# A change to a kernel

A Trainium2 kernel in Tile. Each change is traced through the code before it is run; then its result is given, and at the end why.

## The inputs

From the reference program:

~~~python
kernel_name = 'mk_adj_resnorm_d2_adj_512_7a4ee6'
def setup_inputs(seed: int = 0):
    np.random.seed(seed)
    _w = jnp.asarray
    def _rec_inputs():
        import jax
        import jax.numpy as jnp
        _gk = jax.random.key(seed)
        x = -0.0002928 + 1 * jax.random.normal(jax.random.fold_in(_gk, 1), (128, 128, 512), jnp.float32)
        _a = jax.random.bernoulli(jax.random.fold_in(_gk, 2), 0.125, (128, 128))
        _af = _a.astype(jnp.float32)
        adj = _af
        return x, adj
    x, adj = _rec_inputs()
    def _L0_gnn_setup():
        import jax, jax.numpy as jnp
        import numpy as np
        B, N, D, H = (4, 2048, 512, 8)
        HD = D // H
        key = jax.random.key(seed)
        ks = jax.random.split(key, 10)
        x = jax.random.normal(ks[0], (B, N, D), dtype=jnp.float32)
        adj = (jax.random.uniform(ks[1], (N, N)) < 0.1).astype(jnp.float32)
        s = 1.0 / np.sqrt(D)
        Wq = jax.random.normal(ks[2], (D, D), dtype=jnp.float32) * s
        Wk = jax.random.normal(ks[3], (D, D), dtype=jnp.float32) * s
        Wv = jax.random.normal(ks[4], (D, D), dtype=jnp.float32) * s
        Wo = jax.random.normal(ks[5], (D, D), dtype=jnp.float32) * s
        bq = jnp.zeros((D,), jnp.float32)
        bk = jnp.zeros((D,), jnp.float32)
        bv = jnp.zeros((D,), jnp.float32)
        bo = jnp.zeros((D,), jnp.float32)
        return {'x': x, 'adj': adj, 'Wq': Wq, 'bq': bq, 'Wk': Wk, 'bk': bk, 'Wv': Wv, 'bv': bv, 'Wo': Wo, 'bo': bo}
    _L0_gnn_all = _L0_gnn_setup()
    _L0_gnn_in = {k: v for k, v in _L0_gnn_all.items() if k in ('Wq', 'bq', 'Wk', 'bk', 'Wv', 'bv', 'Wo', 'bo', )}
    del _L0_gnn_all
    def _L1_gnn_setup():
        import jax, jax.numpy as jnp
        import numpy as np
        ALPHA = 0.2
        key = jax.random.key(seed)
        k0, k1, k2, k3 = jax.random.split(key, 4)
        B, N, C, F = (64, 1024, 512, 512)
        x = jax.random.normal(k0, (B, N, C), dtype=jnp.float32)
        W = jax.random.normal(k1, (C, F), dtype=jnp.float32) * (1.414 / np.sqrt(C + F))
        a = jax.random.normal(k2, (2 * F, 1), dtype=jnp.float32) * (1.414 / np.sqrt(2 * F + 1))
        beta = jnp.ones((1,), dtype=jnp.float32)
        mask = (jax.random.uniform(k3, (N, N)) < 0.3).astype(jnp.float32)
        return {'x': x, 'W': W, 'a': a, 'beta': beta, 'mask': mask}
    _L1_gnn_all = _L1_gnn_setup()
    _L1_gnn_in = {k: v for k, v in _L1_gnn_all.items() if k in ('W', 'a', 'beta', )}
    del _L1_gnn_all
    return {
        "x": x,
        "adj": adj,
        "L0_gnn_Wq": _L0_gnn_in["Wq"],
        "L0_gnn_bq": _L0_gnn_in["bq"],
        "L0_gnn_Wk": _L0_gnn_in["Wk"],
        "L0_gnn_bk": _L0_gnn_in["bk"],
        "L0_gnn_Wv": _L0_gnn_in["Wv"],
        "L0_gnn_bv": _L0_gnn_in["bv"],
        "L0_gnn_Wo": _L0_gnn_in["Wo"],
        "L0_gnn_bo": _L0_gnn_in["bo"],
        "L1_gnn_W": _L1_gnn_in["W"],
        "L1_gnn_a": _L1_gnn_in["a"],
        "L1_gnn_beta": _L1_gnn_in["beta"],
    }
~~~

## The kernel

This version passes the check below.

~~~python
from contextlib import ExitStack
import concourse.bass as bass
import concourse.tile as tile
from concourse import mybir
from concourse.masks import make_identity
from concourse._compat import with_exitstack
F32 = mybir.dt.float32
AF = mybir.ActivationFunctionType
ALU = mybir.AluOpType
AX = mybir.AxisListType
P = 128
Q = 32
EPS = 1e-5
ALPHA = 0.2
NEG = 1000000000.0
@with_exitstack
def gnn_two_layers(
    ctx: ExitStack,
    tc: tile.TileContext,
    x: bass.AP,
    adj: bass.AP,
    wq: bass.AP,
    bq: bass.AP,
    wk: bass.AP,
    bk: bass.AP,
    wv: bass.AP,
    bv: bass.AP,
    wo: bass.AP,
    bo: bass.AP,
    w1: bass.AP,
    a1: bass.AP,
    beta: bass.AP,
    out: bass.AP,
):
    nc = tc.nc
    B, N, D = x.shape
    H = 8
    HD = D // H
    NC = D // P
    HP = H // 2
    G = 2
    NG = B // G
    HF = D // 2
    SCALE = 1.0 / HD**0.5
    assert N == P and NC == 2 * G and HP == NC
    cpool = ctx.enter_context(tc.tile_pool(name="const", bufs=1))
    grp = ctx.enter_context(tc.tile_pool(name="grp", bufs=2))
    wk2 = ctx.enter_context(tc.tile_pool(name="wk2", bufs=2))
    st = ctx.enter_context(tc.tile_pool(name="st", bufs=3))
    ps_mm = ctx.enter_context(tc.tile_pool(name="ps_mm", bufs=4, space=bass.MemoryType.PSUM))
    ps_tr = ctx.enter_context(tc.tile_pool(name="ps_tr", bufs=2, space=bass.MemoryType.PSUM))
    ps_sc = ctx.enter_context(tc.tile_pool(name="ps_sc", bufs=1, space=bass.MemoryType.PSUM))
    def load_blocks(g):
        t = grp.tile([P, G, 4, P], F32, tag="xb", name=f"xblk_{g}", bufs=3)
        for a in range(4):
            nc.sync.dma_start(
                out=t[a * Q : (a + 1) * Q].rearrange("r t b d -> r (t b) d"),
                in_=x[g * G : (g + 1) * G, :, a * P : (a + 1) * P].rearrange(
                    "t (b r) d -> r (t b) d", r=Q
                ),
            )
        return t
    def load_x(b):
        t = wk2.tile([P, D], F32, tag="x", name=f"x_{b}", bufs=5)
        nc.sync.dma_start(out=t, in_=x[b])
        return t
    def turned(name):
        return cpool.tile([P, NC, D], F32, tag=name, name=name)
    def load_turned(t, src, cols):
        for a in range(4):
            nc.sync.dma_start(
                out=t[a * Q : (a + 1) * Q, :, cols],
                in_=src[a * P : (a + 1) * P, cols].rearrange("(m c) f -> c m f", c=Q),
            )
    def broadcast(pool, src, n, name):
        t = pool.tile([P, n], F32, tag=name, name=name)
        nc.scalar.dma_start(out=t, in_=src.rearrange("(o n) -> o n", o=1).broadcast_to([P, n]))
        return t
    def column(src, name):
        t = cpool.tile([P, NC], F32, tag=name, name=name)
        nc.scalar.dma_start(out=t, in_=src.rearrange("(c p) -> p c", p=P))
        return t
    wv_sb, wq_sb, wk_sb = turned("wv_sb"), turned("wq_sb"), turned("wk_sb")
    xblk = {0: load_blocks(0)}
    for half in range(2):
        cols = slice(half * HF, (half + 1) * HF)
        load_turned(wq_sb, wq, cols)
        load_turned(wk_sb, wk, cols)
        if half == 0:
            bq_c = column(bq, "bq_c")
            bk_c = column(bk, "bk_c")
    load_turned(wv_sb, wv, slice(0, D))
    adj_sb = cpool.tile([P, N], F32, tag="adj_sb", name="adj_sb")
    nc.scalar.dma_start(out=adj_sb, in_=adj)
    xblk[1] = load_blocks(1)
    xn = {0: load_x(0)}
    bo_b = broadcast(cpool, bo, D, "bo_b")
    bv_c = column(bv, "bv_c")
    beta_b = broadcast(cpool, beta, 1, "beta_b")
    a_b = broadcast(grp, a1.rearrange("f o -> (f o)"), 2 * D, "xb0")
    wo_sb = cpool.tile([P, NC, D], F32, tag="wo_sb", name="wo_sb")
    nc.sync.dma_start(out=wo_sb, in_=wo.rearrange("(c p) f -> p c f", p=P))
    w1_sb = cpool.tile([P, NC, D], F32, tag="w1_sb", name="w1_sb")
    nc.sync.dma_start(out=w1_sb, in_=w1.rearrange("(c p) f -> p c f", p=P))
    ident = cpool.tile([P, P], F32, tag="ident", name="ident")
    make_identity(nc, ident)
    mhalf = cpool.tile([P, 1], F32, tag="mhalf", name="mhalf")
    nc.gpsimd.memset(mhalf, -0.5)
    amask = cpool.tile([P, N], F32, tag="amask", name="amask")
    nc.vector.tensor_scalar(amask, adj_sb, 1.0, NEG, ALU.subtract, ALU.mult)
    beta_i = cpool.tile([P, P], F32, tag="beta_i", name="beta_i")
    nc.vector.tensor_scalar(beta_i, ident, beta_b, None, ALU.mult)
    wa_row = [cpool.tile([P, D], F32, tag=f"wa_row{j}", name=f"wa_row{j}") for j in range(2)]
    wa_col = cpool.tile([P, 2, NC], F32, tag="wa_col", name="wa_col")
    def wa_columns():
        for j in range(2):
            for c in range(NC):
                t = wk2.tile([P, D], F32, tag="u", name=f"wa_t_{j}_{c}")
                nc.vector.scalar_tensor_tensor(
                    t, w1_sb[:, c, :], 1.0, a_b[:, j * D : (j + 1) * D], ALU.mult, ALU.mult,
                    accum_out=wa_col[:, j, c : c + 1],
                )
    def wa_rows():
        for j in range(2):
            pt = ps_tr.tile([P, NC, P], F32, tag="tr", name=f"pwa_{j}")
            for c in range(NC):
                nc.tensor.transpose(
                    pt[:, c, :], wa_col[:, j, c : c + 1].broadcast_to([P, P]), ident
                )
            mean = st.tile([P, 1], F32, tag="wm", name=f"wa_mean_{j}")
            row = wa_row[j]
            nc.vector.tensor_copy(row, pt.rearrange("p c n -> p (c n)"))
            nc.vector.reduce_sum(mean, row, axis=AX.X)
            nc.vector.tensor_scalar(mean, mean, 1.0 / D, None, ALU.mult)
            nc.vector.tensor_scalar(row, row, mean, None, ALU.subtract)
    xT, qT, kT, vb = {}, {}, {}, {}
    def turn_x(g, t):
        if t == 0:
            xT[g] = grp.tile([P, NC, G * N], F32, tag="xT", name=f"xT_{g}")
        nc.vector.transpose(
            xT[g][:, :, t * N : (t + 1) * N].rearrange("p m (b r) -> p b m r", r=Q),
            xblk[g][:, t].rearrange("p b (m c) -> p b m c", c=Q),
        )
    def stage_a_v(b):
        g, i = divmod(b, G)
        pv = ps_mm.tile([P, D], F32, tag="mm", name=f"pv_{b}")
        for c in range(NC):
            nc.tensor.matmul(
                pv, xT[g][:, c, i * N : (i + 1) * N], wv_sb[:, c, :],
                start=(c == 0), stop=(c == NC - 1),
            )
        t = wk2.tile([P, D], F32, tag="v", name=f"v_{b}", bufs=3)
        nc.scalar.copy(t, pv)
        vb[b] = t
    def stage_a_qk(g, i, w_sb, b_c, tiles, name):
        if i == 0:
            tiles[g] = grp.tile([P, NC, G * N], F32, tag=name, name=f"{name}_{g}")
        pq = ps_mm.tile([P, 2, G * N], F32, tag="mm", name=f"p{name}_{g}_{i}")
        for k in range(2):
            m = 2 * i + k
            for c in range(NC):
                nc.tensor.matmul(
                    pq[:, k, :], w_sb[:, c, m * P : (m + 1) * P], xT[g][:, c, :],
                    start=(c == 0), stop=(c == NC - 1),
                )
        dst = tiles[g][:, 2 * i : 2 * i + 2, :]
        bias = b_c[:, 2 * i : 2 * i + 2]
        nc.vector.tensor_tensor(
            dst, pq, bias.rearrange("p (m o) -> p m o", o=1).broadcast_to([P, 2, G * N]), ALU.add
        )
    attn, xr = {}, {}
    def stage_b_scores(b):
        g, i = divmod(b, G)
        psc = ps_sc.tile([P, 2, HP, N], F32, tag="sc", name=f"psc_{b}")
        rows = slice(i * N, (i + 1) * N)
        for m in range(HP):
            for j in range(2):
                feats = slice(j * HD, (j + 1) * HD)
                nc.tensor.matmul(
                    psc[:, j, m, :], qT[g][feats, m, rows], kT[g][feats, m, rows],
                    start=True, stop=True,
                )
        return psc
    def stage_b_softmax(b, psc):
        s = wk2.tile([P, H, N], F32, tag="s", name=f"s_{b}")
        nc.vector.scalar_tensor_tensor(
            s, psc.rearrange("p j m n -> p (j m) n"), SCALE,
            amask.rearrange("p (o n) -> p o n", o=1).broadcast_to([P, H, N]),
            ALU.mult, ALU.add,
        )
        nmax = st.tile([P, H], F32, tag="nmax", name=f"nmax_{b}")
        nc.vector.tensor_reduce(nmax, s, AX.X, ALU.max, negate=True)
        rsum = st.tile([P, H], F32, tag="rsum", name=f"rsum_{b}")
        for h in range(H):
            nc.scalar.activation(
                s[:, h, :], s[:, h, :], AF.Exp, bias=nmax[:, h : h + 1],
                accum_out=rsum[:, h : h + 1],
            )
        rinv = st.tile([P, H], F32, tag="rinv", name=f"rinv_{b}")
        nc.vector.reciprocal(rinv, rsum)
        nc.gpsimd.tensor_tensor(
            s, s, rinv.rearrange("p (h o) -> p h o", o=1).broadcast_to([P, H, N]), ALU.mult
        )
        attn[b] = s
        r = wk2.tile([P, D], F32, tag="xr", name=f"xr_{b}", bufs=2)
        nc.gpsimd.tensor_tensor(r, xn.pop(b), bo_b, ALU.add)
        xr[b] = r
    attnT, oT, x1 = {}, {}, {}
    def stage_c_transpose(b, half):
        if half == 0:
            attnT[b] = wk2.tile([P, H, N], F32, tag="attnT", name=f"attnT_{b}")
        pt = ps_tr.tile([P, HP, N], F32, tag="tr", name=f"pat_{b}_{half}")
        for m in range(HP):
            nc.tensor.transpose(pt[:, m, :], attn[b][:, half * HP + m, :], ident)
        dst = attnT[b][:, half * HP : (half + 1) * HP, :]
        if half == 0:
            nc.scalar.copy(dst, pt)
        else:
            nc.vector.tensor_copy(dst, pt)
            del attn[b]
    def stage_c_av(b):
        po = ps_mm.tile([P, NC, N], F32, tag="mm", name=f"po_{b}")
        for m in range(HP):
            for j in range(2):
                h = 2 * m + j
                nc.tensor.matmul(
                    po[j * HD : (j + 1) * HD, m, :],
                    vb[b][:, h * HD : (h + 1) * HD],
                    attnT[b][:, j * HP + m, :],
                    start=True, stop=True,
                )
        t = wk2.tile([P, NC, N], F32, tag="oT", name=f"oT_{b}")
        nc.vector.tensor_tensor(
            t, po, bv_c.rearrange("p (m o) -> p m o", o=1).broadcast_to([P, NC, N]), ALU.add
        )
        oT[b] = t
        del attnT[b], vb[b]
    def rstd_of(src, name):
        stats = st.tile([P, nc.vector.BN_STATS_DIM], F32, tag="stats", name=f"stats_{name}")
        nc.vector.bn_stats(stats, src)
        mv = st.tile([P, nc.vector.BN_AGGR_DIM], F32, tag="mv", name=f"mv_{name}")
        nc.vector.bn_aggr(mv, stats)
        ve = st.tile([P, 1], F32, tag="ve", name=f"ve_{name}")
        nc.vector.tensor_scalar(ve, mv[:, 1:2], EPS, None, ALU.add)
        rstd = st.tile([P, 1], F32, tag="rstd", name=f"rstd_{name}")
        nc.gpsimd.tensor_tensor(rstd, ve, mhalf, ALU.pow)
        return mv, rstd
    def stage_c_out(b):
        pw = ps_mm.tile([P, D], F32, tag="mm", name=f"pw_{b}")
        for c in range(NC):
            nc.tensor.matmul(
                pw, oT[b][:, c, :], wo_sb[:, c, :], start=(c == 0), stop=(c == NC - 1)
            )
        y = wk2.tile([P, D], F32, tag="y", name=f"y_{b}")
        nc.vector.tensor_tensor(y, pw, xr[b], ALU.add)
        mv, rstd = rstd_of(y, f"c{b}")
        s12 = st.tile([P, 2], F32, tag="s12", name=f"s12_{b}")
        for j in (1, 0):
            z = wk2.tile([P, D], F32, tag="u", name=f"ya_{b}_{j}")
            nc.vector.scalar_tensor_tensor(
                z, y, 1.0, wa_row[j], ALU.mult, ALU.mult, accum_out=s12[:, j : j + 1]
            )
        nc.vector.tensor_scalar(s12, s12, rstd, None, ALU.mult)
        att[b] = s12
        t = wk2.tile([P, D], F32, tag="x1", name=f"x1_{b}", bufs=4)
        nc.vector.tensor_scalar(t, y, mv[:, 0:1], rstd, ALU.subtract, ALU.mult)
        x1[b] = t
        del oT[b], xr[b]
    att, zT = {}, {}
    def stage_d_softmax(b):
        s12 = att.pop(b)
        s1 = s12[:, 0:1]
        pb = ps_tr.tile([P, N], F32, tag="tr", name=f"pb_{b}")
        nc.tensor.transpose(pb, s12[:, 1:2].broadcast_to([P, P]), ident)
        v = wk2.tile([P, N], F32, tag="ev", name=f"ev_{b}")
        nc.vector.scalar_tensor_tensor(v, pb, s1, adj_sb, ALU.add, ALU.mult)
        e = wk2.tile([P, N], F32, tag="ee", name=f"ee_{b}")
        nc.vector.scalar_tensor_tensor(e, v, ALPHA, v, ALU.mult, ALU.max)
        nmax = st.tile([P, 1], F32, tag="emax", name=f"emax_{b}")
        nc.vector.tensor_reduce(nmax, e, AX.X, ALU.max, negate=True)
        rsum = st.tile([P, 1], F32, tag="esum", name=f"esum_{b}")
        nc.scalar.activation(e, e, AF.Exp, bias=nmax, accum_out=rsum)
        rinv = st.tile([P, 1], F32, tag="einv", name=f"einv_{b}")
        nc.vector.reciprocal(rinv, rsum)
        t = wk2.tile([P, N], F32, tag="att", name=f"att_{b}")
        nc.vector.scalar_tensor_tensor(t, e, rinv, beta_i, ALU.mult, ALU.add)
        att[b] = t
    def stage_f_transpose(b):
        pt = ps_tr.tile([P, N], F32, tag="tr", name=f"pat1_{b}")
        nc.tensor.transpose(pt, att.pop(b), ident)
        t = wk2.tile([P, N], F32, tag="attT1", name=f"attT1_{b}")
        nc.vector.tensor_copy(t, pt)
        att[b] = t
    def stage_f_aggregate(b):
        pz = ps_mm.tile([P, NC, N], F32, tag="mm", name=f"pz_{b}")
        t = att.pop(b)
        for c in range(NC):
            nc.tensor.matmul(
                pz[:, c, :], x1[b][:, c * P : (c + 1) * P], t, start=True, stop=True
            )
        zT[b] = wk2.tile([P, NC, N], F32, tag="zT", name=f"zT_{b}")
        nc.scalar.copy(zT[b], pz)
    def stage_f_out(b):
        py = ps_mm.tile([P, D], F32, tag="mm", name=f"py_{b}")
        z = zT.pop(b)
        for c in range(NC):
            nc.tensor.matmul(
                py, z[:, c, :], w1_sb[:, c, :], start=(c == 0), stop=(c == NC - 1)
            )
        ex = wk2.tile([P, D], F32, tag="ex", name=f"ex_{b}")
        nc.scalar.activation(ex, py, AF.Exp)
        u = wk2.tile([P, D], F32, tag="u", name=f"u_{b}")
        nc.vector.scalar_tensor_tensor(u, py, 0.0, x1.pop(b), ALU.max, ALU.add)
        nc.vector.scalar_tensor_tensor(u, ex, 1.0, u, ALU.min, ALU.add)
        mv, rstd = rstd_of(u, f"f{b}")
        nmr = st.tile([P, 1], F32, tag="nmr", name=f"nmr_{b}")
        nc.vector.scalar_tensor_tensor(nmr, mv[:, 0:1], -1.0, rstd, ALU.mult, ALU.mult)
        o = wk2.tile([P, D], F32, tag="o", name=f"o_{b}")
        nc.scalar.activation(o, u, AF.Identity, bias=nmr, scale=rstd)
        nc.sync.dma_start(out=out[b], in_=o)
    def step(b):
        g, i = divmod(b + 1, G)
        a, s = g < NG, 0 <= b < B
        c, d = 0 <= b - 1 < B, 0 <= b - 2 < B
        if i == 0 and g + 2 < NG:
            xblk[g + 2] = load_blocks(g + 2)
        if b >= 0 and b + 1 < B:
            xn[b + 1] = load_x(b + 1)
        if a:
            stage_a_qk(g, i, wq_sb, bq_c, qT, "qT")
        if d:
            stage_d_softmax(b - 2)
        if c:
            stage_c_transpose(b - 1, 0)
        if a:
            stage_a_qk(g, i, wk_sb, bk_c, kT, "kT")
        if g + 1 < NG:
            turn_x(g + 1, i)
        if c:
            stage_c_transpose(b - 1, 1)
        if d:
            stage_f_transpose(b - 2)
        if c:
            stage_c_av(b - 1)
        if s:
            psc = stage_b_scores(b)
        if d:
            stage_f_aggregate(b - 2)
        if s:
            stage_b_softmax(b, psc)
            stage_a_v(b)
        if b == 0:
            wa_columns()
        if b == 1:
            wa_rows()
        if c:
            stage_c_out(b - 1)
        if d:
            stage_f_out(b - 2)
    with tc.manual_schedule(engines={mybir.EngineType.PE}):
        for t in range(G):
            turn_x(0, t)
        for b in range(-1, B + 2):
            step(b)
_INS = [
    "x", "adj", "L0_gnn_Wq", "L0_gnn_bq", "L0_gnn_Wk", "L0_gnn_bk", "L0_gnn_Wv", "L0_gnn_bv",
    "L0_gnn_Wo", "L0_gnn_bo", "L1_gnn_W", "L1_gnn_a", "L1_gnn_beta",
]
_OUTS = [((128, 128, 512), "float32")]
def kernel(**inputs):
    import numpy as _np
    import concourse.bacc as _bacc
    import concourse.tile as _tile
    from concourse import mybir as _mybir
    from concourse.bass_utils import run_bass_kernel_spmd as _run
    nc = _bacc.Bacc("TRN2", target_bir_lowering=False, num_devices=1)
    arrays, args = {}, []
    for name in _INS:
        a = _np.ascontiguousarray(inputs[name])
        arrays[f"in_{name}_dram"] = a
        args.append(nc.dram_tensor(f"in_{name}_dram", a.shape, _mybir.dt.from_np(a.dtype), kind="ExternalInput").ap())
    for i, (shape, dtype) in enumerate(_OUTS):
        dt = _mybir.dt.from_np(_np.dtype(dtype))
        args.append(nc.dram_tensor(f"out_{i}_dram", shape, dt, kind="ExternalOutput").ap())
    with _tile.TileContext(nc) as tc:
        gnn_two_layers(tc, *args)
    r = _run(nc, [arrays], core_ids=[0])
    got = tuple(r.results[0][f"out_{i}_dram"] for i in range(len(_OUTS)))
    return got[0]
~~~

## The check

Each version is built for the chip and then run in the instruction-level simulator with its race detector on. The run must end, and the outputs must be finite and agree with the reference within bounds. A version can fail by a data race, a semaphore race, a deadlock, NaN or inf, wrong values, a read of memory that it has not written, or a refusal by the build. The simulator fills memory that was never written with NaN and refuses most reads of bytes that still belong to an earlier tile. Tile gives a tile its slot at its first write; tiles of one tag take their slots in the order in which the code first writes them, while other ready work may be reordered; a deadlock over slots is found when the kernel is built.

## Change 1, to the kernel above

~~~diff
--- before.py
+++ after.py
@@ -13,6 +13,7 @@
 EPS = 1e-5
 ALPHA = 0.2
 NEG = 1000000000.0
+STEP = 41.0
 @with_exitstack
 def gnn_two_layers(
     ctx: ExitStack,
@@ -48,10 +49,10 @@
     wk2 = ctx.enter_context(tc.tile_pool(name="wk2", bufs=2))
     st = ctx.enter_context(tc.tile_pool(name="st", bufs=3))
     ps_mm = ctx.enter_context(tc.tile_pool(name="ps_mm", bufs=4, space=bass.MemoryType.PSUM))
-    ps_tr = ctx.enter_context(tc.tile_pool(name="ps_tr", bufs=2, space=bass.MemoryType.PSUM))
-    ps_sc = ctx.enter_context(tc.tile_pool(name="ps_sc", bufs=1, space=bass.MemoryType.PSUM))
+    ps_sc = ctx.enter_context(tc.tile_pool(name="ps_sc", bufs=2, space=bass.MemoryType.PSUM))
+    scr = ctx.enter_context(tc.tile_pool(name="scr", bufs=4, space=bass.MemoryType.DRAM))
     def load_blocks(g):
-        t = grp.tile([P, G, 4, P], F32, tag="xb", name=f"xblk_{g}", bufs=3)
+        t = grp.tile([P, G, 4, P], F32, tag="xb", name=f"xblk_{g}", bufs=2)
         for a in range(4):
             nc.sync.dma_start(
                 out=t[a * Q : (a + 1) * Q].rearrange("r t b d -> r (t b) d"),
@@ -61,7 +62,7 @@
             )
         return t
     def load_x(b):
-        t = wk2.tile([P, D], F32, tag="x", name=f"x_{b}", bufs=5)
+        t = wk2.tile([P, D], F32, tag="x", name=f"x_{b}", bufs=4)
         nc.sync.dma_start(out=t, in_=x[b])
         return t
     def turned(name):
@@ -93,7 +94,7 @@
     adj_sb = cpool.tile([P, N], F32, tag="adj_sb", name="adj_sb")
     nc.scalar.dma_start(out=adj_sb, in_=adj)
     xblk[1] = load_blocks(1)
-    xn = {0: load_x(0)}
+    xn = {b: load_x(b) for b in range(G)}
     bo_b = broadcast(cpool, bo, D, "bo_b")
     bv_c = column(bv, "bv_c")
     beta_b = broadcast(cpool, beta, 1, "beta_b")
@@ -104,7 +105,7 @@
     nc.sync.dma_start(out=w1_sb, in_=w1.rearrange("(c p) f -> p c f", p=P))
     ident = cpool.tile([P, P], F32, tag="ident", name="ident")
     make_identity(nc, ident)
-    mhalf = cpool.tile([P, 1], F32, tag="mhalf", name="mhalf")
+    mhalf = cpool.tile([P, G], F32, tag="mhalf", name="mhalf")
     nc.gpsimd.memset(mhalf, -0.5)
     amask = cpool.tile([P, N], F32, tag="amask", name="amask")
     nc.vector.tensor_scalar(amask, adj_sb, 1.0, NEG, ALU.subtract, ALU.mult)
@@ -122,7 +123,7 @@
                 )
     def wa_rows():
         for j in range(2):
-            pt = ps_tr.tile([P, NC, P], F32, tag="tr", name=f"pwa_{j}")
+            pt = ps_mm.tile([P, NC, P], F32, tag="mm", name=f"pwa_{j}")
             for c in range(NC):
                 nc.tensor.transpose(
                     pt[:, c, :], wa_col[:, j, c : c + 1].broadcast_to([P, P]), ident
@@ -133,7 +134,7 @@
             nc.vector.reduce_sum(mean, row, axis=AX.X)
             nc.vector.tensor_scalar(mean, mean, 1.0 / D, None, ALU.mult)
             nc.vector.tensor_scalar(row, row, mean, None, ALU.subtract)
-    xT, qT, kT, vb = {}, {}, {}, {}
+    xT, qT, kT, pqk, vb, pv = {}, {}, {}, {}, {}, {}
     def turn_x(g, t):
         if t == 0:
             xT[g] = grp.tile([P, NC, G * N], F32, tag="xT", name=f"xT_{g}")
@@ -141,227 +142,299 @@
             xT[g][:, :, t * N : (t + 1) * N].rearrange("p m (b r) -> p b m r", r=Q),
             xblk[g][:, t].rearrange("p b (m c) -> p b m c", c=Q),
         )
-    def stage_a_v(b):
-        g, i = divmod(b, G)
-        pv = ps_mm.tile([P, D], F32, tag="mm", name=f"pv_{b}")
+    def qk_chunk(g, m, w_sb, name):
+        if m % 2 == 0:
+            pqk[name] = ps_mm.tile([P, 2, G * N], F32, tag="mm", name=f"p{name}_{g}_{m}")
         for c in range(NC):
             nc.tensor.matmul(
-                pv, xT[g][:, c, i * N : (i + 1) * N], wv_sb[:, c, :],
+                pqk[name][:, m % 2, :], w_sb[:, c, m * P : (m + 1) * P], xT[g][:, c, :],
                 start=(c == 0), stop=(c == NC - 1),
             )
-        t = wk2.tile([P, D], F32, tag="v", name=f"v_{b}", bufs=3)
-        nc.scalar.copy(t, pv)
-        vb[b] = t
-    def stage_a_qk(g, i, w_sb, b_c, tiles, name):
-        if i == 0:
+    def qk_evict(g, m, tiles, b_c, name):
+        if m == 0:
             tiles[g] = grp.tile([P, NC, G * N], F32, tag=name, name=f"{name}_{g}")
-        pq = ps_mm.tile([P, 2, G * N], F32, tag="mm", name=f"p{name}_{g}_{i}")
-        for k in range(2):
-            m = 2 * i + k
-            for c in range(NC):
-                nc.tensor.matmul(
-                    pq[:, k, :], w_sb[:, c, m * P : (m + 1) * P], xT[g][:, c, :],
-                    start=(c == 0), stop=(c == NC - 1),
-                )
-        dst = tiles[g][:, 2 * i : 2 * i + 2, :]
-        bias = b_c[:, 2 * i : 2 * i + 2]
+        bias = b_c[:, m : m + 2].rearrange("p (m o) -> p m o", o=1)
         nc.vector.tensor_tensor(
-            dst, pq, bias.rearrange("p (m o) -> p m o", o=1).broadcast_to([P, 2, G * N]), ALU.add
-        )
-    attn, xr = {}, {}
-    def stage_b_scores(b):
-        g, i = divmod(b, G)
-        psc = ps_sc.tile([P, 2, HP, N], F32, tag="sc", name=f"psc_{b}")
+            tiles[g][:, m : m + 2, :], pqk[name], bias.broadcast_to([P, 2, G * N]), ALU.add
+        )
+    def v_product(b):
+        g, i = divmod(b, G)
+        pv[b] = ps_mm.tile([P, D], F32, tag="mm", name=f"pv_{b}")
+        for c in range(NC):
+            nc.tensor.matmul(
+                pv[b], xT[g][:, c, i * N : (i + 1) * N], wv_sb[:, c, :],
+                start=(c == 0), stop=(c == NC - 1),
+            )
+    def v_evict(b):
+        vb[b] = wk2.tile([P, D], F32, tag="v", name=f"v_{b}", bufs=4)
+        nc.scalar.copy(vb[b], pv.pop(b))
+    psc, s_t, nmax, rsum, rinv, sb, scr_t, ab, xr = {}, {}, {}, {}, {}, {}, {}, {}, {}
+    def scores(b):
+        g, i = divmod(b, G)
+        psc[b] = ps_sc.tile([P, 2, HP, N], F32, tag="sc", name=f"psc_{b}")
         rows = slice(i * N, (i + 1) * N)
         for m in range(HP):
             for j in range(2):
                 feats = slice(j * HD, (j + 1) * HD)
                 nc.tensor.matmul(
-                    psc[:, j, m, :], qT[g][feats, m, rows], kT[g][feats, m, rows],
+                    psc[b][:, j, m, :], qT[g][feats, m, rows], kT[g][feats, m, rows],
                     start=True, stop=True,
                 )
-        return psc
-    def stage_b_softmax(b, psc):
-        s = wk2.tile([P, H, N], F32, tag="s", name=f"s_{b}")
+    def mask(b):
+        s_t[b] = wk2.tile([P, H, N], F32, tag="s", name=f"s_{b}")
         nc.vector.scalar_tensor_tensor(
-            s, psc.rearrange("p j m n -> p (j m) n"), SCALE,
+            s_t[b], psc.pop(b).rearrange("p j m n -> p (j m) n"), SCALE,
             amask.rearrange("p (o n) -> p o n", o=1).broadcast_to([P, H, N]),
             ALU.mult, ALU.add,
         )
-        nmax = st.tile([P, H], F32, tag="nmax", name=f"nmax_{b}")
-        nc.vector.tensor_reduce(nmax, s, AX.X, ALU.max, negate=True)
-        rsum = st.tile([P, H], F32, tag="rsum", name=f"rsum_{b}")
+    def row_max(b):
+        nmax[b] = st.tile([P, H], F32, tag="nmax", name=f"nmax_{b}")
+        nc.vector.tensor_reduce(nmax[b], s_t[b], AX.X, ALU.max, negate=True)
+    def exps(b):
+        rsum[b] = st.tile([P, H], F32, tag="rsum", name=f"rsum_{b}")
         for h in range(H):
             nc.scalar.activation(
-                s[:, h, :], s[:, h, :], AF.Exp, bias=nmax[:, h : h + 1],
-                accum_out=rsum[:, h : h + 1],
-            )
-        rinv = st.tile([P, H], F32, tag="rinv", name=f"rinv_{b}")
-        nc.vector.reciprocal(rinv, rsum)
-        nc.gpsimd.tensor_tensor(
-            s, s, rinv.rearrange("p (h o) -> p h o", o=1).broadcast_to([P, H, N]), ALU.mult
-        )
-        attn[b] = s
-        r = wk2.tile([P, D], F32, tag="xr", name=f"xr_{b}", bufs=2)
-        nc.gpsimd.tensor_tensor(r, xn.pop(b), bo_b, ALU.add)
-        xr[b] = r
-    attnT, oT, x1 = {}, {}, {}
-    def stage_c_transpose(b, half):
+                s_t[b][:, h, :], s_t[b][:, h, :], AF.Exp, bias=nmax[b][:, h : h + 1],
+                accum_out=rsum[b][:, h : h + 1],
+            )
+    def row_inv(b):
+        rinv[b] = st.tile([P, H], F32, tag="rinv", name=f"rinv_{b}")
+        nc.vector.reciprocal(rinv[b], rsum.pop(b))
+    def normalise(b):
+        sb[b] = wk2.tile([P, 4, H, Q], F32, tag="sb", name=f"sb_{b}")
+        s = s_t.pop(b)
+        for h in range(H):
+            nc.scalar.mul(
+                sb[b][:, :, h, :], s[:, h, :].rearrange("p (b c) -> p b c", c=Q),
+                rinv[b][:, h : h + 1],
+            )
+    def attn_write(b):
+        scr_t[b] = scr.tile([P, 4, H * Q], F32, tag="scr", name=f"scr_{b}")
+        nc.sync.dma_start(out=scr_t[b], in_=sb.pop(b).rearrange("p b h c -> p b (h c)"))
+    def attn_read(b):
+        ab[b] = wk2.tile([P, 4, H * Q], F32, tag="ab", name=f"ab_{b}")
+        for n in range(4):
+            nc.sync.dma_start(
+                out=ab[b][n * Q : (n + 1) * Q],
+                in_=scr_t[b][:, n, :].rearrange("(a r) e -> r a e", r=Q),
+            )
+    def residual(b):
+        xr[b] = wk2.tile([P, D], F32, tag="xr", name=f"xr_{b}", bufs=4)
+        nc.gpsimd.tensor_tensor(xr[b], xn.pop(b), bo_b, ALU.add)
+    attnT, po, oT, pw, y, x1, stats, mv, ve, rstd, s12 = ({} for _ in range(11))
+    def turn_attn(b, half):
         if half == 0:
             attnT[b] = wk2.tile([P, H, N], F32, tag="attnT", name=f"attnT_{b}")
-        pt = ps_tr.tile([P, HP, N], F32, tag="tr", name=f"pat_{b}_{half}")
-        for m in range(HP):
-            nc.tensor.transpose(pt[:, m, :], attn[b][:, half * HP + m, :], ident)
-        dst = attnT[b][:, half * HP : (half + 1) * HP, :]
-        if half == 0:
-            nc.scalar.copy(dst, pt)
-        else:
-            nc.vector.tensor_copy(dst, pt)
-            del attn[b]
-    def stage_c_av(b):
-        po = ps_mm.tile([P, NC, N], F32, tag="mm", name=f"po_{b}")
+        rows = slice(2 * half, 2 * half + 2)
+        nc.vector.transpose(
+            attnT[b].rearrange("p h (a r) -> p a h r", r=Q)[:, rows],
+            ab[b].rearrange("p a (h c) -> p a h c", c=Q)[:, rows],
+        )
+    def attend(b):
+        po[b] = ps_mm.tile([P, NC, N], F32, tag="mm", name=f"po_{b}")
         for m in range(HP):
             for j in range(2):
                 h = 2 * m + j
                 nc.tensor.matmul(
-                    po[j * HD : (j + 1) * HD, m, :],
+                    po[b][j * HD : (j + 1) * HD, m, :],
                     vb[b][:, h * HD : (h + 1) * HD],
                     attnT[b][:, j * HP + m, :],
                     start=True, stop=True,
                 )
-        t = wk2.tile([P, NC, N], F32, tag="oT", name=f"oT_{b}")
+    def attend_evict(b):
+        oT[b] = wk2.tile([P, NC, N], F32, tag="oT", name=f"oT_{b}")
         nc.vector.tensor_tensor(
-            t, po, bv_c.rearrange("p (m o) -> p m o", o=1).broadcast_to([P, NC, N]), ALU.add
-        )
-        oT[b] = t
-        del attnT[b], vb[b]
-    def rstd_of(src, name):
-        stats = st.tile([P, nc.vector.BN_STATS_DIM], F32, tag="stats", name=f"stats_{name}")
-        nc.vector.bn_stats(stats, src)
-        mv = st.tile([P, nc.vector.BN_AGGR_DIM], F32, tag="mv", name=f"mv_{name}")
-        nc.vector.bn_aggr(mv, stats)
-        ve = st.tile([P, 1], F32, tag="ve", name=f"ve_{name}")
-        nc.vector.tensor_scalar(ve, mv[:, 1:2], EPS, None, ALU.add)
-        rstd = st.tile([P, 1], F32, tag="rstd", name=f"rstd_{name}")
-        nc.gpsimd.tensor_tensor(rstd, ve, mhalf, ALU.pow)
-        return mv, rstd
-    def stage_c_out(b):
-        pw = ps_mm.tile([P, D], F32, tag="mm", name=f"pw_{b}")
+            oT[b], po.pop(b),
+            bv_c.rearrange("p (m o) -> p m o", o=1).broadcast_to([P, NC, N]), ALU.add,
+        )
+    def project(b):
+        pw[b] = ps_mm.tile([P, D], F32, tag="mm", name=f"pw_{b}")
         for c in range(NC):
             nc.tensor.matmul(
-                pw, oT[b][:, c, :], wo_sb[:, c, :], start=(c == 0), stop=(c == NC - 1)
-            )
-        y = wk2.tile([P, D], F32, tag="y", name=f"y_{b}")
-        nc.vector.tensor_tensor(y, pw, xr[b], ALU.add)
-        mv, rstd = rstd_of(y, f"c{b}")
-        s12 = st.tile([P, 2], F32, tag="s12", name=f"s12_{b}")
-        for j in (1, 0):
-            z = wk2.tile([P, D], F32, tag="u", name=f"ya_{b}_{j}")
-            nc.vector.scalar_tensor_tensor(
-                z, y, 1.0, wa_row[j], ALU.mult, ALU.mult, accum_out=s12[:, j : j + 1]
-            )
-        nc.vector.tensor_scalar(s12, s12, rstd, None, ALU.mult)
-        att[b] = s12
-        t = wk2.tile([P, D], F32, tag="x1", name=f"x1_{b}", bufs=4)
-        nc.vector.tensor_scalar(t, y, mv[:, 0:1], rstd, ALU.subtract, ALU.mult)
-        x1[b] = t
-        del oT[b], xr[b]
-    att, zT = {}, {}
-    def stage_d_softmax(b):
-        s12 = att.pop(b)
-        s1 = s12[:, 0:1]
-        pb = ps_tr.tile([P, N], F32, tag="tr", name=f"pb_{b}")
-        nc.tensor.transpose(pb, s12[:, 1:2].broadcast_to([P, P]), ident)
-        v = wk2.tile([P, N], F32, tag="ev", name=f"ev_{b}")
-        nc.vector.scalar_tensor_tensor(v, pb, s1, adj_sb, ALU.add, ALU.mult)
-        e = wk2.tile([P, N], F32, tag="ee", name=f"ee_{b}")
-        nc.vector.scalar_tensor_tensor(e, v, ALPHA, v, ALU.mult, ALU.max)
-        nmax = st.tile([P, 1], F32, tag="emax", name=f"emax_{b}")
-        nc.vector.tensor_reduce(nmax, e, AX.X, ALU.max, negate=True)
-        rsum = st.tile([P, 1], F32, tag="esum", name=f"esum_{b}")
-        nc.scalar.activation(e, e, AF.Exp, bias=nmax, accum_out=rsum)
-        rinv = st.tile([P, 1], F32, tag="einv", name=f"einv_{b}")
-        nc.vector.reciprocal(rinv, rsum)
-        t = wk2.tile([P, N], F32, tag="att", name=f"att_{b}")
-        nc.vector.scalar_tensor_tensor(t, e, rinv, beta_i, ALU.mult, ALU.add)
-        att[b] = t
-    def stage_f_transpose(b):
-        pt = ps_tr.tile([P, N], F32, tag="tr", name=f"pat1_{b}")
-        nc.tensor.transpose(pt, att.pop(b), ident)
-        t = wk2.tile([P, N], F32, tag="attT1", name=f"attT1_{b}")
-        nc.vector.tensor_copy(t, pt)
-        att[b] = t
-    def stage_f_aggregate(b):
-        pz = ps_mm.tile([P, NC, N], F32, tag="mm", name=f"pz_{b}")
-        t = att.pop(b)
+                pw[b], oT[b][:, c, :], wo_sb[:, c, :], start=(c == 0), stop=(c == NC - 1)
+            )
+    def residual_sum(b):
+        y[b] = wk2.tile([P, D], F32, tag="y", name=f"y_{b}")
+        nc.vector.tensor_tensor(y[b], pw.pop(b), xr.pop(b), ALU.add)
+    def bn_stats(src, b, name):
+        stats[b] = st.tile([P, nc.vector.BN_STATS_DIM], F32, tag="stats", name=f"stats_{name}_{b}")
+        nc.vector.bn_stats(stats[b], src[b])
+    def bn_aggr(b, name):
+        g, i = divmod(b, G)
+        if i == 0:
+            mv[name, g] = st.tile(
+                [P, G, nc.vector.BN_AGGR_DIM], F32, tag=f"mv{name}", name=f"mv_{name}_{g}"
+            )
+        nc.vector.bn_aggr(mv[name, g][:, i, :], stats.pop(b))
+    def add_eps(g, name):
+        ve[name, g] = st.tile([P, G], F32, tag=f"ve{name}", name=f"ve_{name}_{g}")
+        nc.vector.tensor_scalar(ve[name, g], mv[name, g][:, :, 1], EPS, None, ALU.add)
+    def inv_std(g, name):
+        rstd[name, g] = st.tile([P, G], F32, tag=f"rstd{name}", name=f"rstd_{name}_{g}")
+        nc.gpsimd.tensor_tensor(rstd[name, g], ve.pop((name, g)), mhalf, ALU.pow)
+    def row_product(b, j):
+        g, i = divmod(b, G)
+        if i == 0 and j == 0:
+            s12[g] = st.tile([P, G, 2], F32, tag="s12", name=f"s12_{g}")
+        z = wk2.tile([P, D], F32, tag="u", name=f"ya_{b}_{j}")
+        nc.vector.scalar_tensor_tensor(
+            z, y[b], 1.0, wa_row[j], ALU.mult, ALU.mult, accum_out=s12[g][:, i, j : j + 1]
+        )
+    def scale_s(g):
+        s = st.tile([P, G, 2], F32, tag="s12n", name=f"s12n_{g}")
+        r = rstd["c", g].rearrange("p (i o) -> p i o", o=1).broadcast_to([P, G, 2])
+        nc.vector.tensor_tensor(s, s12[g], r, ALU.mult)
+        s12[g] = s
+    def norm_c(b):
+        g, i = divmod(b, G)
+        x1[b] = wk2.tile([P, D], F32, tag="x1", name=f"x1_{b}", bufs=4)
+        nc.vector.tensor_scalar(
+            x1[b], y.pop(b), mv["c", g][:, i, 0:1], rstd["c", g][:, i : i + 1],
+            ALU.subtract, ALU.mult,
+        )
+    pb, ev, ee, emax, esum, einv, att, pat, attT = ({} for _ in range(9))
+    def spread_s2(g):
+        pb[g] = ps_mm.tile([P, G, N], F32, tag="mm", name=f"pb_{g}")
+        for i in range(G):
+            nc.tensor.transpose(pb[g][:, i, :], s12[g][:, i, 1:2].broadcast_to([P, P]), ident)
+    def edge(g, i):
+        if i == 0:
+            ev[g] = wk2.tile([P, G, N], F32, tag="ev", name=f"ev_{g}")
+        nc.vector.scalar_tensor_tensor(
+            ev[g][:, i, :], pb[g][:, i, :], s12[g][:, i, 0:1], adj_sb, ALU.add, ALU.mult
+        )
+    def leaky(g):
+        ee[g] = wk2.tile([P, G, N], F32, tag="ee", name=f"ee_{g}")
+        nc.vector.scalar_tensor_tensor(ee[g], ev[g], ALPHA, ev[g], ALU.mult, ALU.max)
+    def edge_max(g):
+        emax[g] = st.tile([P, G], F32, tag="emax", name=f"emax_{g}")
+        nc.vector.tensor_reduce(emax[g], ee[g], AX.X, ALU.max, negate=True)
+    def edge_exp(g):
+        esum[g] = st.tile([P, G], F32, tag="esum", name=f"esum_{g}")
+        for i in range(G):
+            nc.scalar.activation(
+                ee[g][:, i, :], ee[g][:, i, :], AF.Exp, bias=emax[g][:, i : i + 1],
+                accum_out=esum[g][:, i : i + 1],
+            )
+    def edge_inv(g):
+        einv[g] = st.tile([P, G], F32, tag="einv", name=f"einv_{g}")
+        nc.vector.reciprocal(einv[g], esum.pop(g))
+    def weights(g, i):
+        if i == 0:
+            att[g] = wk2.tile([P, G, N], F32, tag="att", name=f"att_{g}")
+        nc.vector.scalar_tensor_tensor(
+            att[g][:, i, :], ee[g][:, i, :], einv[g][:, i : i + 1], beta_i, ALU.mult, ALU.add
+        )
+    def turn_weights(g):
+        pat[g] = ps_mm.tile([P, G, N], F32, tag="mm", name=f"pat_{g}")
+        for i in range(G):
+            nc.tensor.transpose(pat[g][:, i, :], att[g][:, i, :], ident)
+    def weights_evict(g):
+        attT[g] = wk2.tile([P, G, N], F32, tag="attT", name=f"attT_{g}")
+        nc.vector.tensor_copy(attT[g], pat.pop(g))
+    pz, zT, py, ex, u, nmr, o_t = ({} for _ in range(7))
+    def aggregate(b):
+        g, i = divmod(b, G)
+        pz[b] = ps_mm.tile([P, NC, N], F32, tag="mm", name=f"pz_{b}")
         for c in range(NC):
             nc.tensor.matmul(
-                pz[:, c, :], x1[b][:, c * P : (c + 1) * P], t, start=True, stop=True
-            )
+                pz[b][:, c, :], x1[b][:, c * P : (c + 1) * P], attT[g][:, i, :],
+                start=True, stop=True,
+            )
+    def aggregate_evict(b):
         zT[b] = wk2.tile([P, NC, N], F32, tag="zT", name=f"zT_{b}")
-        nc.scalar.copy(zT[b], pz)
-    def stage_f_out(b):
-        py = ps_mm.tile([P, D], F32, tag="mm", name=f"py_{b}")
-        z = zT.pop(b)
+        nc.scalar.copy(zT[b], pz.pop(b))
+    def transform(b):
+        py[b] = ps_mm.tile([P, D], F32, tag="mm", name=f"py_{b}")
         for c in range(NC):
             nc.tensor.matmul(
-                py, z[:, c, :], w1_sb[:, c, :], start=(c == 0), stop=(c == NC - 1)
-            )
-        ex = wk2.tile([P, D], F32, tag="ex", name=f"ex_{b}")
-        nc.scalar.activation(ex, py, AF.Exp)
-        u = wk2.tile([P, D], F32, tag="u", name=f"u_{b}")
-        nc.vector.scalar_tensor_tensor(u, py, 0.0, x1.pop(b), ALU.max, ALU.add)
-        nc.vector.scalar_tensor_tensor(u, ex, 1.0, u, ALU.min, ALU.add)
-        mv, rstd = rstd_of(u, f"f{b}")
-        nmr = st.tile([P, 1], F32, tag="nmr", name=f"nmr_{b}")
-        nc.vector.scalar_tensor_tensor(nmr, mv[:, 0:1], -1.0, rstd, ALU.mult, ALU.mult)
-        o = wk2.tile([P, D], F32, tag="o", name=f"o_{b}")
-        nc.scalar.activation(o, u, AF.Identity, bias=nmr, scale=rstd)
-        nc.sync.dma_start(out=out[b], in_=o)
-    def step(b):
-        g, i = divmod(b + 1, G)
-        a, s = g < NG, 0 <= b < B
-        c, d = 0 <= b - 1 < B, 0 <= b - 2 < B
-        if i == 0 and g + 2 < NG:
-            xblk[g + 2] = load_blocks(g + 2)
-        if b >= 0 and b + 1 < B:
-            xn[b + 1] = load_x(b + 1)
-        if a:
-            stage_a_qk(g, i, wq_sb, bq_c, qT, "qT")
-        if d:
-            stage_d_softmax(b - 2)
-        if c:
-            stage_c_transpose(b - 1, 0)
-        if a:
-            stage_a_qk(g, i, wk_sb, bk_c, kT, "kT")
-        if g + 1 < NG:
-            turn_x(g + 1, i)
-        if c:
-            stage_c_transpose(b - 1, 1)
-        if d:
-            stage_f_transpose(b - 2)
-        if c:
-            stage_c_av(b - 1)
-        if s:
-            psc = stage_b_scores(b)
-        if d:
-            stage_f_aggregate(b - 2)
-        if s:
-            stage_b_softmax(b, psc)
-            stage_a_v(b)
-        if b == 0:
-            wa_columns()
-        if b == 1:
-            wa_rows()
-        if c:
-            stage_c_out(b - 1)
-        if d:
-            stage_f_out(b - 2)
-    with tc.manual_schedule(engines={mybir.EngineType.PE}):
-        for t in range(G):
-            turn_x(0, t)
-        for b in range(-1, B + 2):
-            step(b)
+                py[b], zT[b][:, c, :], w1_sb[:, c, :], start=(c == 0), stop=(c == NC - 1)
+            )
+    def elu_exp(b):
+        ex[b] = wk2.tile([P, D], F32, tag="ex", name=f"ex_{b}")
+        nc.scalar.activation(ex[b], py[b], AF.Exp)
+    def elu_max(b):
+        u[b] = wk2.tile([P, D], F32, tag="uf", name=f"u_{b}", bufs=3)
+        nc.vector.scalar_tensor_tensor(u[b], py.pop(b), 0.0, x1.pop(b), ALU.max, ALU.add)
+    def elu_sum(b):
+        nc.vector.scalar_tensor_tensor(u[b], ex.pop(b), 1.0, u[b], ALU.min, ALU.add)
+    def shift(g):
+        nmr[g] = st.tile([P, G], F32, tag="nmr", name=f"nmr_{g}")
+        nc.vector.scalar_tensor_tensor(
+            nmr[g], mv["f", g][:, :, 0], -1.0, rstd["f", g], ALU.mult, ALU.mult
+        )
+    def norm_f(b):
+        g, i = divmod(b, G)
+        o_t[b] = wk2.tile([P, D], F32, tag="o", name=f"o_{b}")
+        nc.scalar.activation(
+            o_t[b], u.pop(b), AF.Identity,
+            bias=nmr[g][:, i : i + 1], scale=rstd["f", g][:, i : i + 1],
+        )
+    def store(b):
+        nc.sync.dma_start(out=out[b], in_=o_t.pop(b))
+    def fetch_blocks(g):
+        if g not in xblk:
+            xblk[g] = load_blocks(g)
+    def fetch_x(b):
+        if b not in xn:
+            xn[b] = load_x(b)
+    pieces = []
+    def at(place, fn, *args):
+        pieces.append((place, len(pieces), fn, args))
+    def lay(g):
+        t0 = g * STEP
+        b0, b1 = g * G, g * G + 1
+        def put(*rows):
+            for place, fn, *args in rows:
+                at(t0 + place, fn, *args)
+        put(
+            (-52.0, fetch_blocks, g), (-14.0, fetch_x, b0), (-13.0, fetch_x, b1),
+            (19.7, attn_write, b0), (22.2, attn_write, b1),
+            (22.7, attn_read, b0), (25.2, attn_read, b1),
+            (87.5, store, b0), (88.0, store, b1),
+            (-23.1, qk_chunk, g, 0, wq_sb, "qT"), (-21.4, qk_chunk, g, 1, wq_sb, "qT"),
+            (-19.7, qk_chunk, g, 2, wq_sb, "qT"), (-17.7, qk_chunk, g, 3, wq_sb, "qT"),
+            (-16.0, qk_chunk, g, 0, wk_sb, "kT"), (-14.2, qk_chunk, g, 1, wk_sb, "kT"),
+            (-12.3, qk_chunk, g, 2, wk_sb, "kT"), (-8.7, qk_chunk, g, 3, wk_sb, "kT"),
+            (2.0, scores, b0), (2.9, scores, b1), (4.0, v_product, b0), (7.5, v_product, b1),
+            (41.0, attend, b0), (41.9, attend, b1), (52.0, project, b0), (55.4, project, b1),
+            (64.2, spread_s2, g), (69.6, turn_weights, g),
+            (71.5, aggregate, b0), (72.4, aggregate, b1),
+            (75.2, transform, b0), (78.6, transform, b1),
+            (-32.0, turn_x, g, 0), (-31.3, turn_x, g, 1),
+            (-18.3, qk_evict, g, 0, qT, bq_c, "qT"), (-15.9, qk_evict, g, 2, qT, bq_c, "qT"),
+            (-11.6, qk_evict, g, 0, kT, bk_c, "kT"), (-6.7, qk_evict, g, 2, kT, bk_c, "kT"),
+            (4.2, mask, b0), (5.4, row_max, b0), (6.6, mask, b1), (7.9, row_max, b1),
+            (11.3, row_inv, b0), (17.7, row_inv, b1),
+            (30.1, turn_attn, b0, 0), (30.8, turn_attn, b0, 1),
+            (31.5, turn_attn, b1, 0), (32.2, turn_attn, b1, 1),
+            (43.6, attend_evict, b0), (44.3, attend_evict, b1),
+            (55.7, residual_sum, b0), (56.4, bn_stats, y, b0, "c"), (57.1, row_product, b0, 0),
+            (57.8, row_product, b0, 1), (58.5, bn_aggr, b0, "c"),
+            (59.1, residual_sum, b1), (59.8, bn_stats, y, b1, "c"), (60.5, bn_aggr, b1, "c"),
+            (60.7, add_eps, g, "c"), (60.9, row_product, b1, 0), (61.5, row_product, b1, 1),
+            (62.2, scale_s, g), (62.4, norm_c, b0), (63.0, norm_c, b1),
+            (64.5, edge, g, 0), (64.8, edge, g, 1), (65.2, leaky, g), (65.6, edge_max, g),
+            (67.4, edge_inv, g), (67.5, weights, g, 0), (67.8, weights, g, 1),
+            (69.9, weights_evict, g),
+            (78.7, elu_max, b0), (79.4, elu_sum, b0), (80.1, bn_stats, u, b0, "f"),
+            (80.8, bn_aggr, b0, "f"),
+            (82.1, elu_max, b1), (82.8, elu_sum, b1), (83.5, bn_stats, u, b1, "f"),
+            (84.2, bn_aggr, b1, "f"), (84.3, add_eps, g, "f"), (86.0, shift, g),
+            (6.9, exps, b0), (11.4, v_evict, b0), (12.0, exps, b1), (16.7, v_evict, b1),
+            (17.3, normalise, b0), (19.6, normalise, b1), (66.0, edge_exp, g),
+            (72.5, aggregate_evict, b0), (73.4, aggregate_evict, b1),
+            (78.6, elu_exp, b0), (82.0, elu_exp, b1), (86.2, norm_f, b0), (87.0, norm_f, b1),
+            (3.6, residual, b0), (4.9, residual, b1),
+            (60.8, inv_std, g, "c"), (84.5, inv_std, g, "f"),
+        )
+    for g in range(NG):
+        lay(g)
+    at(STEP - 6.0, wa_columns)
+    at(STEP + 10.9, wa_rows)
+    with tc.manual_schedule():
+        for _, _, fn, args in sorted(pieces, key=lambda p: p[:2]):
+            fn(*args)
 _INS = [
     "x", "adj", "L0_gnn_Wq", "L0_gnn_bq", "L0_gnn_Wk", "L0_gnn_bk", "L0_gnn_Wv", "L0_gnn_bv",
     "L0_gnn_Wo", "L0_gnn_bo", "L1_gnn_W", "L1_gnn_a", "L1_gnn_beta",
~~~

### Trace

1. Hunks in order.
- Constants: `STEP = 41.0` is added.
- Pools: `ps_tr` is dropped, `ps_sc` goes to 2 bufs, and a DRAM pool `scr` is added with 4 bufs. `xb` goes 3→2 and `x` 5→4.
- Prologue: `xn` holds b=0 and 1, and `mhalf` is [P,G].
- `wa_rows` takes its PSUM tile from tag `mm`.
- The stages become small functions that hand tiles over through dicts (`pqk`, `pv`, `psc`, `s_t`, ...).
- Attention is turned by a DRAM round trip (`sb`, `scr`, `ab`) and `nc.vector.transpose`.
- Layer 2 works per group of two.
- `pieces` are sorted by place and called under `tc.manual_schedule()`.

2. PSUM space. An `mm` tile is 512 fp32 = 2 KiB = one bank, so 4 bufs take 4 banks. `psc` is [P,2,4,128] fp32 = 4 KiB, or 2 banks, ×2 bufs = 4. The sum is 8 of 8 banks, which fits.

3. SBUF space, KiB per partition. Constants: five weights 40 plus about 8. `grp`: xb 8, xb0 8, xT 8, qT 8, kT 8 = 40. `wk2`: x 8, u 4, v 8, s 8, sb 8, ab 8, xr 8, attnT 8, oT 4, y 4, x1 8, ev/ee/att/attT 8, zT 4, ex 4, uf 6, o 4 = 102. `st` is a few KiB. The total is near 197, below the roughly 208 usable that the Trainium skill gives for SBUF, with more than 5 KiB to spare.

4. Do the `mm` slots deadlock in the sorted order? Places folded into one period of 41, as first write to last read:
- po 0.0–2.6 and 0.9–3.3; v 4.0–11.4 and 7.5–16.7
- pw 11.0–14.7 and 14.4–18.1
- qT chunks from 17.9 and 21.3, kT from 25.0 and 28.7, with the last eviction at 34.3
- pb 23.2–23.8, pat 28.6–28.9
- pz 30.5–31.5 and 31.4–32.4
- py 34.2–37.7 and 37.6–41.1

At most three are live at once in steady state. The one-off `wa_rows` at 51.9 (10.9 folded) finds v0 and v1 live plus its own two tiles, which is 4, and its reads come inside the same call. Four bufs cover this.

5. SBUF lifetimes. `xr` lives 3.6→55.7, at two tiles per 41, so four are live at the peak, with bufs 4. `v` lives 11.4→41.0 with bufs 4; the next pair comes at 52.4. `x1` lives 62.4→82.1. `xb` lives -52→-31.3, and groups 0 and 1 are preloaded, so `if g not in xblk` skips them. `xT` lives -32→7.5 with bufs 2; the next comes at 9. `x` lives -14→4.9. `s` and `sb` end before the next period. No first write waits on a reader placed later.

6. Is the attention turn right? `normalise` stores sb[q,n,h,c] = s[q,h,32n+c]/sum. `attn_write` (19.7, 22.2) follows `normalise` (17.3, 19.6). `attn_read` gives ab[32n+r,a,(h c)] = scr[32a+r,n,(h c)]. The 32×32 block transpose then writes attnT[32n+c,h,32a+r] = attn[32a+r,h,32n+c], the key-by-query layout that `attend` needs. The read after write through the DRAM tile `scr_t[b]` is a dependency on a pool tile, which Tile orders. This closes.

7. Now the projection handover. `qk_chunk` has `if m % 2 == 0:` followed by `pqk[name] = ps_mm.tile(...)`, so the dict key is only the name, "qT" or "kT". `qk_evict(g, m, ...)` reads whatever `pqk[name]` holds when it is called. Is the tile of chunks 0 and 1 still there at its eviction?

The qT places are: chunk 0 at -23.1, chunk 1 at -21.4, chunk 2 at -19.7, evict 0 at -18.3, chunk 3 at -17.7, evict 2 at -15.9. By hand for g=0:
- Chunk 0 makes tile A, `pqT_0_0`, and writes A[:,0,:].
- Chunk 1 writes A[:,1,:].
- Chunk 2 is even, so it makes tile B, `pqT_0_2`, rebinds `pqk["qT"]` to B and writes B[:,0,:].
- Evict 0 reads `pqk[name]`, which is B, over [P,2,256]. B[:,1,:] has had no write.
- Chunk 3 writes B[:,1,:] only afterwards.
- Evict 2 reads B again, now correctly.

8. Could some ordering let chunk 3 write first? Python calls the pieces in sorted order, so the VectorE read of B is traced before chunk 3's matmul. Tile then makes that matmul wait for the read, as a write after read. The read therefore precedes the write on every schedule.

9. What lies in B[:,1,:]? For g=0, A is the first `mm` tile and B the second. Nothing has used `ps_mm` before: `wa_rows` comes at 51.9 and the first v product at 4.0. With A not recycled or with fresh slots, B's upper 1 KiB was never written. Even if A's slot were reused (A has no reader at all), those bytes would belong to an earlier tile. Both are the same kind of fault. Chunk 2's `start=True` clears bits over its bank, but its data covers only the lower 256 columns, and the Trainium skill says that clearing touches bits, not data.

10. kT repeats it: chunk 2 at -12.3 precedes evict 0 at -11.6, with chunk 3 at -8.7. A middle group such as g=30 and the last, g=63, run the same relative places, so there too B's unwritten half is read and A is never read. Had the bytes been finite, qT chunks 0 and 1 would still hold the wrong product.

11. Remaining handovers. `pv`, `psc`, `po`, `pw`, `pz` and `py` are keyed by b, and `pb` and `pat` by g. `py` is popped by `elu_max` (78.7, 82.1) after `elu_exp` (78.6, 82.0). `stats` is keyed by b and is popped before its "f" pass binds that key again. `mv` and `rstd` are keyed by name and group. `wa_columns` at 35 and `wa_rows` at 51.9 precede the first `row_product` at 57.1. `rinv` is written at 11.3 and 17.7, before `normalise` at 17.3 and 19.6. Only `pqk` loses its tile.

12. Weighing. Space and slot order hold, so the build should finish without a deadlock. The first eviction in group 0 then reads half a PSUM tile that no matmul has written, on every schedule. NaN and wrong values would only follow from that read, so the unwritten read is expected first.

Verdict before the run: it reads memory that it has not written, or goes out of bounds (chance of passing: 3 in 100).

### Result

The version read memory that it had not written, or went out of bounds.

~~~text
RuntimeError: Attempt to read data for psum tensor pqT_0_2_158 (id: 2) accessed memory that's partially uninitialized
~~~

## Trying a fix

Step 7 found this: `pqT_0_2` is its tile B, made by chunk 2 and read by `qk_evict` of m=0 before chunk 3; step 10 finds the same for kT. Each pair of chunks needs its own key, which keeps all places as laid.

~~~diff
--- before.py
+++ after.py
@@ -145,8 +145,8 @@
     def qk_chunk(g, m, w_sb, name):
         if m % 2 == 0:
-            pqk[name] = ps_mm.tile([P, 2, G * N], F32, tag="mm", name=f"p{name}_{g}_{m}")
+            pqk[name, m] = ps_mm.tile([P, 2, G * N], F32, tag="mm", name=f"p{name}_{g}_{m}")
         for c in range(NC):
             nc.tensor.matmul(
-                pqk[name][:, m % 2, :], w_sb[:, c, m * P : (m + 1) * P], xT[g][:, c, :],
+                pqk[name, m - m % 2][:, m % 2, :], w_sb[:, c, m * P : (m + 1) * P], xT[g][:, c, :],
                 start=(c == 0), stop=(c == NC - 1),
             )
@@ -156,5 +156,5 @@
         bias = b_c[:, m : m + 2].rearrange("p (m o) -> p m o", o=1)
         nc.vector.tensor_tensor(
-            tiles[g][:, m : m + 2, :], pqk[name], bias.broadcast_to([P, 2, G * N]), ALU.add
+            tiles[g][:, m : m + 2, :], pqk.pop((name, m)), bias.broadcast_to([P, 2, G * N]), ALU.add
         )
     def v_product(b):
~~~

Chunks 0 and 1 fill the tile under m=0, chunks 2 and 3 the one under m=2, and each eviction pops its own full tile. The first tile now lives until its eviction: folded, 17.9 to 22.7 for qT and 25.0 to 29.4 for kT. With `pat` at 28.6 and the second kT tile at 28.7, three `mm` tiles are live against 4 bufs. The remaining risk is a fault in later stages that the first stop hid. Chance of passing: 88 in 100.

The patched version passed the check.

The patch cures the fault: on the same check both halves of each tile are written before the eviction that pops it. It keeps every place as laid; the only new wait is that the next tile in the first tile's slot waits for its eviction, a read that the data needs. The three changed lines ran together, so none is proven alone; the patched version was not run on a chip. Placing each m=0 eviction between chunks 1 and 2 would be another mend, at the cost of the laid places.

## Why change 1 failed

The rule that decides the case is Python's: a dict key gives the tile bound to it at the moment of the call. `pieces` are called in sorted order, so that binding fixes which tile the traced read names, and no scheduling can change it afterwards. Before the change, `pq` was local to `stage_a_qk`, filled and evicted in one call.

A chip would be harmed (not run). `qT` chunks 0 and 1 would take chunk 2's product and stale bytes; the Trainium skill's PSUM page says bytes a matmul does not write keep their old data.

The trace in hindsight. The forecast was right. Step 7 decided it, by following the key `pqk[name]` through the sorted places; step 8 closed the only escape, chunk 3 landing first.

Step 3's "near 197" does not follow from its own parts: 40 + 8 + 40 + 102 = 190 KiB, and the `st` tiles hold a few floats per partition, so the sum stays only slightly above 190. The conclusion that it fits is unchanged.

The patched version passes with the same pools and places, which bears out in the simulator steps 2 to 6 on space, slot order, lifetimes and the DRAM turn. No second fault showed.

To carry over. When a change splits a produce-and-evict routine into separately placed pieces that share a tile through a dict, list the rebinding and the reads of each key in call order, and check that no new tile takes the key before the old one's last read.
